# A change to a kernel

A Trainium2 kernel in raw Bass. Each change is traced through the code before it is run; then its result is given, and at the end why.

## The inputs

The reference program's inputs, by name, type and shape:

~~~text
L0_attn_x: float32 [2, 1024, 128]
L0_attn_W_qkv_v: float32 [32, 128]
L0_attn_W_qkv_u: float32 [384, 32]
L0_attn_W_o_v: float32 [32, 128]
L0_attn_W_o_u: float32 [128, 32]
L0_ffn_gate_w: float32 [128, 32]
L0_ffn_shared_gate_w: float32 [128, 256]
L0_ffn_shared_up_w: float32 [128, 256]
L0_ffn_shared_down_w: float32 [256, 128]
L0_ffn_routed_gate_w: float32 [32, 128, 256]
L0_ffn_routed_up_w: float32 [32, 128, 256]
L0_ffn_routed_down_w: float32 [32, 256, 128]
~~~

## The kernel

This version passes the check below. Parts that the changes do not touch are left out, as marked.

~~~python
from contextlib import ExitStack
import concourse.bass as bass
from concourse import mybir
F32 = mybir.dt.float32
BF16 = mybir.dt.bfloat16
I32 = mybir.dt.int32
U32 = mybir.dt.uint32
ALU = mybir.AluOpType
ACT = mybir.ActivationFunctionType
AX_X = mybir.AxisListType.X
P = 128
BANK = 512
TILES = 16
QUADS = TILES // 4
TOKENS = TILES * P
EXPERTS = 32
INNER = 256
WROW = 3 * INNER
SLOT_TILES = 48
ROW = P + 4
NOWHERE = 4 * TOKENS
EPS = 1e-5
HEADS = 16
HD = 8
SEQ = 1024
GH = 4
GROUPS = 2 * HEADS // GH
UNITS = 2 * GROUPS
CHUNKS = SEQ // P
QW = 512
STEPS = CHUNKS * GH
AHEAD = 6
MBLOCKS = GH * QW // P
Q_PARTS = (0, 0, 1, 1, 0, 2)
K_PARTS = (0, 1, 0, 1, 2, 0)
MROW = 96
SCALE = float(HD) ** -0.5
class Tally:
    def __init__(self, sem):
        self.sem, self.base, self.n = sem, 0, 0
    def done(self, ins):
        ins.then_inc(self.sem, 1)
        self.n += 1
        return self.base + self.n
def at_least(eng, sem, value):
    if not isinstance(value, int) or value > 0:
        eng.wait_ge(sem, value)
def build(nc, x_in, w_qkv_v, w_qkv_ut, w_o_v, w_o_ut, gate_w, sh_gate, sh_up, sh_down, r_gate, r_up, r_down, out):
    x_view = x_in.rearrange("b (t p) h -> p (b t) h", p=P)
    out_view = out.rearrange("b (t p) h -> p (b t) h", p=P)
    with ExitStack() as ctx:
        def sb(name, shape, dt=F32):
            return ctx.enter_context(nc.sbuf_tensor(name, shape, dt))
        def sem(name):
            return ctx.enter_context(nc.semaphore(name))
        rows_dram = [nc.dram_tensor(f"rows{n}", (SLOT_TILES * P, ROW), F32, kind="Internal").ap() for n in range(2)]
        y_dram = [nc.dram_tensor(f"y{n}", (TOKENS, P), F32, kind="Internal").ap() for n in range(2)]
        parts_dram = nc.dram_tensor("parts", (2, 3, 2 * P, SEQ), BF16, kind="Internal").ap()
        pair = [ctx.enter_context(nc.psum_tensor(f"pair{i}", [P, 2 * BANK], F32)) for i in range(2)]
        bank = [pair[i // 2][:, i % 2 * BANK:(i % 2 + 1) * BANK] for i in range(4)]
        bank += [ctx.enter_context(nc.psum_tensor(f"bank{i}", [P, BANK], F32))[:, :] for i in range(4, 8)]
        w_exp = sb("w_exp", [P, EXPERTS * WROW])
        w_sh = sb("w_sh", [P, WROW])
        gate_sb = sb("gate_sb", [P, EXPERTS])
# ... lines 65 to 68 left out
        w_qkv = sb("w_qkv", [P, 3 * P])
        w_out = sb("w_out", [P, P])
        xres = sb("xres", [P, TILES, P])
        xn = sb("xn", [P, TILES, ROW])
        xnT = sb("xnT", [P, TOKENS])
# ... lines 74 to 76 left out
        before = sb("before", [P, P], BF16)
# ... lines 78 to 88 left out
        rstd = sb("rstd", [P, TILES])
        newton = sb("newton", [P, TILES])
        shift = sb("shift", [P, TILES])
# ... lines 92 to 107 left out
        slot_token = sb("slot_token", [P, 8], I32)
        arena = sb("arena", [P, 8 * BANK])
        silu_sb = [arena[:, i * BANK:(i + 1) * BANK] for i in range(2)]
        h_sh = [[arena[:, (2 + 2 * i + c) * BANK:(3 + 2 * i + c) * BANK] for c in range(2)] for i in range(2)]
        h_sb = [arena[:, 6 * BANK + i * INNER:6 * BANK + (i + 1) * INNER] for i in range(2)]
        hT_sb = [arena[:, 7 * BANK + i * INNER:7 * BANK + (i + 1) * INNER] for i in range(2)]
        part_sb = [arena[:, i * 768:(i + 1) * 768].bitcast(BF16).rearrange("p (c t) -> p c t", c=3) for i in range(2)]
        rest_sb = [arena[:, (3 + i) * BANK:(4 + i) * BANK] for i in range(2)]
        prob = [arena[:, i * BANK:(i + 1) * BANK] for i in range(8)]
        arena2 = sb("arena2", [P, 2, CHUNKS, GH, 32])
        flat2 = arena2[:, :, :, :, :].rearrange("p a c h d -> p (a c h d)")
        hit = flat2[:, 0:512].rearrange("p (t e) -> p t e", e=EXPERTS)
        cand = flat2[:, 512:1024].rearrange("p (t e) -> p t e", e=EXPERTS)
        place = flat2[:, 1024:1536].rearrange("p (t e) -> p t e", e=EXPERTS)
# ... lines 122 to 125 left out
        v_all5 = v_all[:, :, :].rearrange("p g (c h d) -> p g c h d", c=CHUNKS, h=GH)
        q_stack = [sb(f"q_stack{i}", [P, 2, GH, QW], BF16) for i in range(2)]
        k_stack = [sb(f"k_stack{i}", [P, GH, SEQ], BF16) for i in range(2)]
# ... lines 129 to 138 left out
        stacks_cleared = sem("stacks_cleared")
# ... lines 140 to 148 left out
        xn_act_ready = sem("xn_act_ready")
        out_ready = sem("out_ready")
        xnT_ps = sem("xnT_ps")
        xnT_ready = sem("xnT_ready")
# ... lines 153 to 178 left out
        y_stored = [sem(f"y_stored{i}") for i in range(4)]
        stores_begun = sem("stores_begun")
        y_loaded = [sem(f"y_loaded{g}") for g in range(QUADS)]
        qk_ps = sem("qk_ps")
        part0_sb = sem("part0_sb")
        rest_ready = sem("rest_ready")
        part1_sb = sem("part1_sb")
        part2_sb = sem("part2_sb")
        parts_stored = [sem(f"parts_stored{i}") for i in range(2)]
        v_ps = sem("v_ps")
        v_sb = sem("v_sb")
        stack_loaded = [sem(f"stack_loaded{i}") for i in range(2)]
        vgrp_ready = sem("vgrp_ready")
        smax_ps = sem("smax_ps")
        smax_read = sem("smax_read")
        mparts_ready = sem("mparts_ready")
        mT_ps = sem("mT_ps")
        mT_ready = sem("mT_ready")
# ... lines 197 to 203 left out
        yT_ps = sem("yT_ps")
        yT_ready = sem("yT_ready")
        proj_ps = sem("proj_ps")
        stored = sem("stored")
        xn_tile = lambda t: xn[:, t, 0:P]
        quad = lambda g: slice(4 * g, 4 * g + 4)
        block = ctx.enter_context(nc.Block())
        @block.sync
        def _(sp):
            for g in range(QUADS):
                sp.dma_start(xres[:, quad(g), :], x_view[:, quad(g), :]).then_inc(x_loaded[g], 16)
            for dst, src in ((gate_sb[:, :], gate_w), (w_sh[:, 0:INNER], sh_gate), (w_sh[:, INNER:2 * INNER], sh_up),
                             (w_sh[:, 2 * INNER:].rearrange("p (c h) -> p c h", c=2), sh_down.rearrange("(c p) h -> p c h", p=P)),
                             (wv_sb[:, :], w_qkv_v), (wut_sb[:, :], w_qkv_ut), (wov_sb[:, :], w_o_v), (wout_sb[:, :], w_o_ut)):
                sp.dma_start(dst, src).then_inc(small_loaded, 16)
            sp.wait_ge(consts_ready, 1)
            def prefill(n):
                sp.dma_start(rows_dram[n].rearrange("(j p) r -> p j r", p=P),
                             empty_row[:, :].unsqueeze(1).broadcast_to([P, SLOT_TILES, ROW])).then_inc(prefilled[n], 16)
            prefill(0)
            w3 = w_exp[:, :].rearrange("p (e w) -> p e w", w=WROW)
            step = EXPERTS // 4
            for e in range(0, EXPERTS, step):
                sp.dma_start(w3[:, e:e + step, 0:INNER], r_gate[e:e + step].rearrange("e h i -> h e i")).then_inc(experts_loaded, 16)
                sp.dma_start(w3[:, e:e + step, INNER:2 * INNER], r_up[e:e + step].rearrange("e h i -> h e i")).then_inc(experts_loaded, 16)
                for c in range(2):
                    sp.dma_start(w3[:, e:e + step, 2 * INNER + c * P:2 * INNER + (c + 1) * P],
                                 r_down[e:e + step, c * P:(c + 1) * P, :].rearrange("e p h -> p e h")).then_inc(experts_loaded, 16)
            prefill(1)
            def ffn(n):
                sp.wait_ge(scattered, 16 * TILES * (n + 1))
                def load(j, r):
                    at_least(sp, xeT_ps, n * SLOT_TILES + j - 3)
                    at_least(sp, ids_done, n * SLOT_TILES + j - 3)
                    sp.dma_start(xe[r][:, :], rows_dram[n][bass.ds(j * P, P), :]).then_inc(xe_loaded[r], 16)
                for r in range(4):
                    load(r, r)
# ... lines 241 to 243 left out
                for i in range(4):
                    sp.wait_ge(y_stored[i], 4 * SLOT_TILES * (n + 1))
                y_view = y_dram[n].rearrange("(t p) h -> p t h", p=P)
                for g in range(QUADS):
                    sp.dma_start(y_back[:, quad(g), :], y_view[:, quad(g), :]).then_inc(y_loaded[g], 16)
            def attention():
                for i in range(8):
                    b, qk, half = i // 4, i // 2 % 2, i % 2
                    sp.wait_ge(part2_sb, i + 1)
                    sp.dma_start(parts_dram[qk, :, b * P:(b + 1) * P, half * BANK:(half + 1) * BANK].rearrange("c p t -> p c t"),
                                 part_sb[i % 2]).then_inc(parts_stored[i % 2], 16)
                def load_stacks(g, r):
                    for term in range(len(Q_PARTS)):
                        rows = slice(term * HD, (term + 1) * HD)
                        src = [parts_dram[qk, part, bass.ds(g * GH * HD, GH * HD), :].rearrange("(h d) t -> d h t", d=HD)
                               for qk, part in enumerate((Q_PARTS[term], K_PARTS[term]))]
                        for half in range(2):
                            sp.dma_start(q_stack[r][rows, half, :, :], src[0][:, :, half * QW:(half + 1) * QW]).then_inc(stack_loaded[r], 16)
                        sp.dma_start(k_stack[r][rows, :, :], src[1]).then_inc(stack_loaded[r], 16)
                def load_m(u):
                    half, r = u[1] % 2, u[1] // 2 % 2
                    sp.wait_ge(mT_ready, u[0] + 1)
                    for c in range(3):
                        dst = q_stack[r][MROW + c:MROW + c + 1, half, :, :].rearrange("o h t -> o (h t)")
                        src = mT[c * MBLOCKS:(c + 1) * MBLOCKS, :]
                        sp.dma_start(dst, src).then_inc(m_loaded[half], 16)
                sp.wait_ge(stacks_cleared, 1)
                for i in range(2):
                    sp.wait_ge(parts_stored[i], 32)
                load_stacks(0, 0)
                load_stacks(1, 1)
                for i in range(2):
                    sp.wait_ge(parts_stored[i], 64)
                load_m((0, 0))
                with sp.Fori(0, GROUPS // 2 - 1) as k:
                    for s in range(4):
                        load_m((4 * k + s + 1, s + 1))
                        if s % 2:
                            sp.wait_ge(pv_done, CHUNKS * (4 * k + s + 1))
                            load_stacks(2 * k + s // 2 + 2, s // 2)
                for s in range(3):
                    load_m((UNITS - 4 + s + 1, s + 1))
# ... lines 286 to 288 left out
            for g in range(QUADS):
                sp.wait_ge(out_ready, g + 1)
                sp.dma_start(out_view[:, quad(g), :], xres[:, quad(g), :]).then_inc(stored, 16)
            sp.wait_ge(stored, 16 * QUADS)
        @block.gpsimd
        def _(pool):
            own = Tally(pool_own)
            nc.gpsimd.memset(empty_row[:, 0:P], 0.0)
            nc.gpsimd.memset(empty_row[:, P:ROW].bitcast(I32), NOWHERE).then_inc(consts_ready, 1)
            nc.gpsimd.memset(identf[:, :], 0.0)
            nc.gpsimd.memset(identb[:, :], 0.0)
# ... lines 300 to 338 left out
            def attention():
                pool.wait_ge(xn_ready, QUADS + 1)
                nc.gpsimd.memset(mpart[:, :, :], 0.0)
                for i in range(2):
                    last = nc.gpsimd.memset(arena2[:, i], 0.0)
                pool.wait_ge(pool_own, own.done(last))
                def values(g, r):
                    src = v_all[:, bass.ds(g, 1), :].rearrange("p o (c h d) -> p (o c) h d", c=CHUNKS, h=GH)
                    nc.gpsimd.tensor_copy(v_grp[r][:, :, :, 0:HD + 1], src).then_inc(vgrp_ready, 1)
                def m_parts(u, half):
                    pool.wait_ge(smax_read, MBLOCKS * (u + 1))
                    at_least(pool, mT_ps, u)
                    m = rowmax[half][:, :]
                    zero = zeros[:, 0:MBLOCKS]
                    pool.wait_ge(pool_own, own.done(nc.gpsimd.tensor_tensor(mpart[:, 0, :], zero, m, ALU.subtract)))
                    pool.wait_ge(pool_own, own.done(nc.gpsimd.tensor_tensor(mrest[:, :], m, mpart[:, 0, :], ALU.add)))
                    pool.wait_ge(pool_own, own.done(nc.gpsimd.tensor_tensor(mpart[:, 1, :], zero, mrest[:, :], ALU.subtract)))
                    pool.wait_ge(pool_own, own.done(nc.gpsimd.tensor_tensor(mrest[:, :], mrest[:, :], mpart[:, 1, :], ALU.add)))
                    nc.gpsimd.tensor_tensor(mpart[:, 2, :], zero, mrest[:, :], ALU.subtract).then_inc(mparts_ready, 1)
                pool.wait_ge(v_sb, 4)
                values(0, 0)
                values(1, 1)
                m_parts(0, 0)
                per = 16
                start = own.n
                with pool.Fori(0, GROUPS // 2 - 1) as k:
                    own.base, own.n = start + k * per, 0
                    for s in range(4):
                        m_parts(4 * k + s + 1, (s + 1) % 2)
                        if s % 2:
                            pool.wait_ge(pv_done, 8 * (4 * k + s + 1))
                            values(2 * k + s // 2 + 2, s // 2)
                    assert own.n == per
                own.base, own.n = 0, start + per * (GROUPS // 2 - 1)
                for s in range(3):
                    m_parts(UNITS - 4 + s + 1, (s + 1) % 2)
# ... lines 375 to 378 left out
        def _(act):
            def transposed(use):
                act.wait_ge(var_ready, use + 1)
                nc.scalar.activation(std[:, :], var[:, :], ACT.Sqrt).then_inc(std_ready, 1)
                act.wait_ge(rstd_ready, use + 1)
                for g in range(QUADS + 1):
                    if g < QUADS:
                        for t in range(4 * g + 2, 4 * g + 4):
                            ins = nc.scalar.activation(xn_tile(t), xres[:, t, :], ACT.Identity, scale=rstd[:, t:t + 1],
                                                       bias=shift[:, t:t + 1])
                        ins.then_inc(xn_act_ready, 1)
                    if g:
                        act.wait_ge(xnT_ps, use * QUADS + g)
                        nc.scalar.activation(xnT[:, (g - 1) * BANK:g * BANK], bank[(g - 1) % 2], ACT.Copy).then_inc(xnT_ready, 1)
            def ffn(n):
                transposed(2 * n)
                act.wait_ge(top_ready, n + 1)
                nc.scalar.activation(escore[:, :], top[:, :], ACT.Exp, scale=-1.0).then_inc(escore_ready, 1)
                for i in range(2 * QUADS):
                    act.wait_ge(shg_ps, 8 * n + i + 1)
                    at_least(act, shh_sb, 8 * n + i - 1)
                    nc.scalar.activation(silu_sb[i % 2], bank[5 * (i % 2)][:, :], ACT.Silu).then_inc(shsilu_sb, 1)
                base = n * SLOT_TILES
                def x_out(j, r):
                    act.wait_ge(xeT_ps, base + j + 1)
                    at_least(act, gu_ps, base + j - 1)
                    nc.scalar.activation(xeT[r % 2][:, :], bank[5 + r % 2][:, 0:P], ACT.Copy).then_inc(xeT_sb, 1)
                def silu(j, r):
                    act.wait_ge(gu_ps, base + j + 1)
                    at_least(act, h_done, base + j - 1)
                    nc.scalar.activation(silu_sb[r % 2][:, 0:INNER], bank[r % 2][:, 0:INNER], ACT.Silu).then_inc(silu_done, 1)
                def y_out(j, r):
                    act.wait_ge(y_ps, base + j + 1)
                    at_least(act, y_stored[r % 4], 4 * (base + j - r % 4))
                    nc.scalar.activation(yb[r % 4][:, :], bank[(4, 7)[r % 2]][:, 0:P], ACT.Copy).then_inc(y_done, 1)
                act.wait_ge(shh_sb, 8 * (n + 1))
                x_out(0, 0)
                def turn(j, r):
# ... lines 417 to 426 left out
                for j in range(SLOT_TILES - 8, SLOT_TILES):
                    turn(j, j)
                for j in range(SLOT_TILES - 3, SLOT_TILES):
                    y_out(j, j)
            def attention():
                act.wait_ge(weights_ps, 1)
                nc.scalar.activation(w_qkv[:, :], bank[7][:, 0:3 * P], ACT.Copy)
                nc.scalar.activation(w_out[:, :], bank[7][:, 3 * P:4 * P], ACT.Copy).then_inc(weights_sb, 1)
                transposed(1)
                for i in range(8):
                    act.wait_ge(qk_ps, i + 1)
                    at_least(act, parts_stored[i % 2], 16 * (i // 2))
                    nc.scalar.activation(part_sb[i % 2][:, 0, :], bank[4 + i % 2][:, :], ACT.Copy).then_inc(part0_sb, 1)
                    act.wait_ge(rest_ready, i + 1)
                    nc.scalar.activation(part_sb[i % 2][:, 1, :], rest_sb[i % 2], ACT.Copy).then_inc(part1_sb, 1)
                def m_out(u):
                    act.wait_ge(mT_ps, u + 1)
                    if not (isinstance(u, int) and u == 0):
                        act.wait_ge(score_ps, STEPS * (u - 1) + 1)
                    nc.scalar.activation(mT[:, :], bank[7][0:3 * MBLOCKS, 0:P // 2].bitcast(BF16), ACT.Copy).then_inc(mT_ready, 1)
                def unit(u, s):
                    for c in range(CHUNKS):
                        for h in range(GH):
                            i = c * GH + h
                            act.wait_ge(score_ps, STEPS * u + i + 1)
                            at_least(act, pv_done, CHUNKS * u + c - 1)
                            nc.scalar.activation(prob[i % 8], bank[4 + i % 2][:, :], ACT.Exp, scale=SCALE).then_inc(prob_ready, 1)
                            if i == 3 and not (isinstance(u, int) and u == 0):
                                sums_out(u - 1)
                            if i == 26 and not (isinstance(u, int) and u == UNITS - 1):
                                m_out(u + 1)
                def sums_out(u):
                    act.wait_ge(pv_done, CHUNKS * (u + 1))
                    at_least(act, o_ps, u)
                    nc.scalar.activation(oT[:, :], bank[6], ACT.Copy).then_inc(oT_ready, 1)
                m_out(0)
                for i in range(2):
                    act.wait_ge(parts_stored[i], 64)
                for s in range(4):
                    unit(s, s)
                with act.Fori(1, GROUPS // 2 - 1) as k:
                    for s in range(4):
                        unit(4 * k + s, s)
                for s in range(4):
                    unit(UNITS - 4 + s, s)
                sums_out(UNITS - 1)
                for g in range(QUADS):
                    act.wait_ge(yT_ps, g + 1)
                    nc.scalar.activation(xnT[:, g * BANK:(g + 1) * BANK], bank[g % 2], ACT.Copy).then_inc(yT_ready, 1)
            ffn(0)
            attention()
            ffn(1)
        @block.vector
        def _(dve):
            own = Tally(dve_own)
            def after(ins):
                dve.wait_ge(dve_own, own.done(ins))
            def normalize(use):
                for g in range(QUADS):
                    rows = xres[:, quad(g), :]
                    if use == 2:
                        dve.wait_ge(proj_ps, g + 1)
                        ins = nc.vector.tensor_tensor(rows, rows, bank[4 + g].rearrange("p (t h) -> p t h", h=P), ALU.add)
                    elif use:
                        dve.wait_ge(y_loaded[g], 16 * ((use + 1) // 2))
                        ins = nc.vector.scalar_tensor_tensor(out=rows, in0=y_back[:, quad(g), :], scalar=0.5, in1=rows,
                                                             op0=ALU.mult, op1=ALU.add)
                        if use == 3:
                            ins.then_inc(out_ready, 1)
                if use == 3:
                    return
                if use:
                    after(ins)
                for t in range(TILES):
                    if use == 0 and t % 4 == 0:
                        dve.wait_ge(x_loaded[t // 4], 16)
                    ins = nc.vector.bn_stats(stats[:, t, :], xres[:, t, :])
                after(ins)
                for t in range(TILES):
                    ins = nc.vector.bn_aggr(mv[:, t, :], stats[:, t, :])
                after(ins)
                nc.vector.tensor_scalar(var[:, :], mv[:, :, 1], EPS, None, ALU.add).then_inc(var_ready, 1)
                dve.wait_ge(std_ready, use + 1)
                after(nc.vector.reciprocal(rstd[:, :], std[:, :]))
                after(nc.vector.tensor_tensor(newton[:, :], rstd[:, :], rstd[:, :], ALU.mult))
                after(nc.vector.tensor_tensor(newton[:, :], newton[:, :], var[:, :], ALU.mult))
                after(nc.vector.tensor_scalar(newton[:, :], newton[:, :], -0.5, 1.5, ALU.mult, ALU.add))
                after(nc.vector.tensor_tensor(rstd[:, :], rstd[:, :], newton[:, :], ALU.mult))
                nc.vector.scalar_tensor_tensor(out=shift[:, :], in0=mv[:, :, 0], scalar=-1.0, in1=rstd[:, :],
                                               op0=ALU.mult, op1=ALU.mult).then_inc(rstd_ready, 1)
                if use == 2:
                    dve.wait_ge(yT_ps, QUADS)
                for g in range(QUADS):
                    for t in range(4 * g, 4 * g + 2):
                        ins = nc.vector.tensor_scalar(xn_tile(t), xres[:, t, :], mv[:, t, 0:1], rstd[:, t:t + 1],
                                                      ALU.subtract, ALU.mult)
                    ins.then_inc(xn_ready, 1)
            def ffn(n):
                dve.wait_ge(consts_ready, 2)
                normalize(2 * n)
# ... lines 527 to 537 left out
                def sh_product(i):
                    dve.wait_ge(shsilu_sb, 8 * n + i + 1)
                    at_least(dve, shy_ps, 4 * n + i // 2 - 1)
                    nc.vector.tensor_tensor(h_sh[i // 2 % 2][i % 2], bank[1 + 5 * (i % 2)][:, :], silu_sb[i % 2],
                                            ALU.mult).then_inc(shh_sb, 1)
                def sh_add(q):
                    dve.wait_ge(shy_ps, 4 * n + q + 1)
                    nc.vector.scalar_tensor_tensor(out=xres[:, quad(q), :], in0=bank[7].rearrange("p (t h) -> p t h", h=P),
                                                   scalar=0.5, in1=xres[:, quad(q), :], op0=ALU.mult, op1=ALU.add)\
                        .then_inc(shy_added, 1)
# ... lines 548 to 582 left out
                def hT_out(j, r):
                    dve.wait_ge(hT_ps, base + j + 1)
                    at_least(dve, y_ps, base + j - 1)
                    nc.vector.tensor_copy(hT_sb[r % 2], bank[2 + r % 2][:, 0:INNER]).then_inc(hT_done, 1)
                def product(j, r):
                    dve.wait_ge(silu_done, base + j + 1)
                    at_least(dve, hT_ps, base + j - 1)
                    nc.vector.tensor_tensor(h_sb[r % 2], bank[r % 2][:, INNER:2 * INNER], silu_sb[r % 2][:, 0:INNER],
                                            ALU.mult).then_inc(h_done, 1)
                def ids(j, r):
                    dve.wait_ge(xe_loaded[r % 4], 4 * (base + j - r % 4) + 16)
                    at_least(dve, y_stored[r % 4], 4 * (base + j - r % 4) - 16)
                    nc.vector.tensor_copy(slot_token[:, r % 8:r % 8 + 1], xe[r % 4][:, P:P + 1].bitcast(I32)).then_inc(ids_done, 1)
# ... lines 596 to 607 left out
                for j in range(SLOT_TILES - 8, SLOT_TILES):
                    turn(j, j)
                for j in range(SLOT_TILES - 2, SLOT_TILES):
                    hT_out(j, j)
            def attention():
                normalize(1)
                def split(i):
                    dve.wait_ge(part0_sb, i + 1)
                    nc.vector.tensor_tensor(rest_sb[i % 2], bank[4 + i % 2][:, :], part_sb[i % 2][:, 0, :],
                                            ALU.subtract).then_inc(rest_ready, 1)
                    dve.wait_ge(part1_sb, i + 1)
                    dve.wait_ge(rest_ready, i + 1)
                    nc.vector.tensor_tensor(part_sb[i % 2][:, 2, :], rest_sb[i % 2], part_sb[i % 2][:, 1, :],
                                            ALU.subtract).then_inc(part2_sb, 1)
                def values_out(i):
                    dve.wait_ge(v_ps, i + 1)
                    b, c0 = i // 2, 4 * (i % 2)
                    src = bank[6 + i % 2][:, :].rearrange("p (c g h d) -> p g c h d", c=4, g=HEADS // GH, h=GH)
                    for g in range(HEADS // GH):
                        ins = nc.vector.tensor_copy(v_all5[:, b * GH + g, c0:c0 + 4, :, 0:HD], src[:, g])
                    ins.then_inc(v_sb, 1)
                dve.wait_ge(stacks_cleared, 1)
                for b in range(2):
                    for i in range(4 * b, 4 * b + 4):
                        split(i)
                    values_out(2 * b)
                    values_out(2 * b + 1)
                def row_max(u, m):
                    i = MBLOCKS * u[0] + m
                    dve.wait_ge(smax_ps, i + 1)
                    at_least(dve, mparts_ready, u[0] - 1)
                    nc.vector.tensor_reduce(rowmax[u[1] % 2][:, m:m + 1], pair[m % 2][:, :], AX_X, ALU.max).then_inc(smax_read, 1)
                def store_norm(u, b, g, half):
                    dve.wait_ge(o_ps, u + 1)
                    o = bank[7].rearrange("p (t h d) -> p t h d", t=4, h=GH)
# ... lines 643 to 649 left out
                def unit(u, s, b, g, first=False, last=9):
                    order = [((u + 1, s + 1), m) for m in range(AHEAD, MBLOCKS)] + [((u + 2, s + 2), m) for m in range(AHEAD)]
                    for i, (v, m) in enumerate(order):
                        if v[1] - s < last:
                            row_max(v, m)
                        if i == 5 and not first:
                            store_norm(u - 1, b, g, (s + 1) % 2)
# ... lines 657 to 682 left out
        def _(pe):
            pe.wait_ge(consts_ready, 2)
            def transposes(use, beside=None):
                for g in range(QUADS):
                    pe.wait_ge(xn_ready, use * QUADS + g + 1)
                    pe.wait_ge(xn_act_ready, use * QUADS + g + 1)
                    at_least(pe, xnT_ready, use * QUADS + g - 1)
                    for t in range(4):
                        ins = nc.tensor.transpose(bank[g % 2][:, t * P:(t + 1) * P], xn_tile(4 * g + t), identf[:, :])
                    ins.then_inc(xnT_ps, 1)
                    if beside and g:
                        beside(g - 1)
                if beside:
                    beside(QUADS - 1)
# ... lines 697 to 746 left out
                def x_transpose(j, r):
                    pe.wait_ge(xe_loaded[r % 4], 4 * (base + j - r % 4) + 16)
                    at_least(pe, xeT_sb, base + j - 1)
                    nc.tensor.transpose(bank[5 + r % 2][:, 0:P], xe[r % 4][:, 0:P], identf[:, :]).then_inc(xeT_ps, 1)
                def weights_of(j):
                    return pe.value_load(woff[0:1, bass.ds(j, 1)], min_val=0, max_val=(EXPERTS - 1) * WROW)
                def gate_up(j, r, e):
                    pe.wait_ge(xeT_sb, base + j + 1)
                    at_least(pe, h_done, base + j - 1)
                    nc.tensor.matmul(bank[r % 2][:, :], xeT[r % 2][:, :], w_exp[:, bass.ds(e, 2 * INNER)],
                                     start=True, stop=True).then_inc(gu_ps, 1)
# ... lines 758 to 796 left out
            def attention():
                pe.wait_ge(y_done, SLOT_TILES)
                nc.tensor.matmul(bank[7][:, 0:3 * P], wv_sb[:, :], wut_sb[:, :], start=True, stop=True)
                nc.tensor.matmul(bank[7][:, 3 * P:4 * P], wov_sb[:, :], wout_sb[:, :], start=True, stop=True).then_inc(weights_ps, 1)
                transposes(1)
                pe.wait_ge(weights_sb, 1)
                for b in range(2):
                    for i in range(4 * b, 4 * b + 4):
                        qk, half = i // 2 % 2, i % 2
                        pe.wait_ge(xnT_ready, QUADS + 2 * b + half + 1)
                        at_least(pe, rest_ready, i - 1)
                        nc.tensor.matmul(bank[4 + i % 2][:, :], w_qkv[:, qk * P:(qk + 1) * P],
                                         xnT[:, (2 * b + half) * BANK:(2 * b + half + 1) * BANK], start=True, stop=True).then_inc(qk_ps, 1)
                    for i in range(2 * b, 2 * b + 2):
                        at_least(pe, v_sb, i - 1)
                        for c in range(4):
                            t = 4 * i + c
                            ins = nc.tensor.matmul(bank[6 + i % 2][:, c * P:(c + 1) * P], xnT[:, t * P:(t + 1) * P],
                                                   w_qkv[:, 2 * P:3 * P], start=True, stop=True)
                        ins.then_inc(v_ps, 1)
                pe.wait_ge(v_sb, 4)
                pe.wait_ge(rest_ready, 8)
                def max_scores(u, m, part):
                    h, t, i = m // 4, m % 4, MBLOCKS * u[0] + m
                    r, half = u[1] // 2 % 2, u[1] % 2
                    if part == 0:
                        at_least(pe, smax_read, i - 1)
                    ins = nc.tensor.matmul(pair[m % 2][:, part * BANK:(part + 1) * BANK], q_stack[r][0:MROW, half, h, t * P:(t + 1) * P],
                                           k_stack[r][0:MROW, h, part * BANK:(part + 1) * BANK], start=True, stop=True)
                    if part == 1:
                        ins.then_inc(smax_ps, 1)
                def scores(u, s, i):
                    c, h, r, half = i // GH, i % GH, s // 2 % 2, s % 2
                    at_least(pe, prob_ready, STEPS * u + i - 1)
                    nc.tensor.matmul(bank[4 + i % 2][:, :], k_stack[r][:, h, c * P:(c + 1) * P],
                                     q_stack[r][:, half, h, :], start=True, stop=True).then_inc(score_ps, 1)
                def weigh(u, s, c):
                    pe.wait_ge(prob_ready, STEPS * u + GH * (c + 1))
                    if c == 0:
                        at_least(pe, oT_ready, u)
# ... lines 837 to 840 left out
                def o_transpose(u):
                    pe.wait_ge(oT_ready, u + 1)
                    at_least(pe, o_normed, u)
                    pe.wait_ge(mT_ready, UNITS if isinstance(u, int) and u + 2 > UNITS else u + 2)
                    for t in range(4):
                        ins = nc.tensor.transpose(bank[7][:, t * P:(t + 1) * P], oT[:, t * P:(t + 1) * P], identf[:, :])
                    ins.then_inc(o_ps, 1)
                def m_transpose(u):
                    pe.wait_ge(mparts_ready, u + 1)
                    at_least(pe, o_normed, u - 1)
                    nc.tensor.transpose(bank[7][:, 0:P // 2].bitcast(BF16),
                                        mpart[:, :, :].rearrange("p c m -> p (c m)"), identb[:, :]).then_inc(mT_ps, 1)
                def unit(u, s, quarter, first=False, last=9):
                    if s % 2 == 0:
                        pe.wait_ge(vgrp_ready, 2 * quarter + s // 2 + 1)
                    pe.wait_ge(m_loaded[s % 2], 48 * (2 * quarter + s // 2 + 1))
                    order = [((u + 1, s + 1), m) for m in range(AHEAD, MBLOCKS)] + [((u + 2, s + 2), m) for m in range(AHEAD)]
                    def values_before(c):
                        if c:
                            weigh(u, s, c - 1)
                        elif not first:
                            weigh(u - 1, s - 1 + 4, CHUNKS - 1)
                    for c in range(CHUNKS):
                        scores(u, s, GH * c)
                        scores(u, s, GH * c + 1)
                        if 2 * c == MBLOCKS - AHEAD and s % 2 == 0 and last > 2:
                            pe.wait_ge(stack_loaded[(s // 2 + 1) % 2], 16 * 18 * (quarter + (s + 2) // 4 + 1))
                        for v, m in order[2 * c:2 * c + 2]:
                            if v[1] - s < last:
                                max_scores(v, m, 0)
                                max_scores(v, m, 1)
                        if c == 6 and last > 1:
                            m_transpose(u + 1)
                        if last < 9 and order[2 * c][0][1] - s >= last:
                            values_before(c)
                        scores(u, s, GH * c + 2)
                        scores(u, s, GH * c + 3)
                        if not (last < 9 and order[2 * c][0][1] - s >= last):
                            values_before(c)
                        if c == 2 and not first:
                            o_transpose(u - 1)
                pe.wait_ge(stack_loaded[0], 16 * 18)
                for m in range(MBLOCKS):
                    for part in range(2):
                        max_scores((0, 0), m, part)
                for m in range(AHEAD):
                    for part in range(2):
                        max_scores((1, 1), m, part)
                    if m == 2:
                        m_transpose(0)
                for s in range(4):
                    unit(s, s, 0, first=(s == 0))
# ... lines 893 to 916 left out
_ORDER = ["x", "w_qkv_v", "w_qkv_ut", "w_o_v", "w_o_ut", "gate_w", "sh_gate", "sh_up", "sh_down", "r_gate", "r_up", "r_down"]
def kernel(L0_attn_x, L0_attn_W_qkv_v, L0_attn_W_qkv_u, L0_attn_W_o_v, L0_attn_W_o_u, L0_ffn_gate_w,
# ... lines 919 to 928 left out
    for name, a in zip(_ORDER, arrays):
        a = np.ascontiguousarray(a)
        given[f"in_{name}"] = a
        args.append(nc.dram_tensor(f"in_{name}", a.shape, mybir.dt.from_np(a.dtype), kind="ExternalInput").ap())
    out = nc.dram_tensor("out", given["in_x"].shape, F32, kind="ExternalOutput").ap()
# ... lines 934 to 936 left out
~~~

## The check

Each version is built for the chip and then run in the instruction-level simulator with its race detector on. The run must end, and the outputs must be finite and agree with the reference within bounds. A version can fail by a data race, a semaphore race, a deadlock, NaN or inf, wrong values, a read of memory that it has not written, or a refusal by the build. The simulator fills memory that was never written with NaN and refuses most reads of bytes that still belong to an earlier tile. The race detector takes semaphore waits and drains, with what follows from them, as order. Queue order serves between TensorE's matmuls and transposes, except in the row-tile case below; on another engine it does not order a compute instruction's write after an earlier compute instruction's read, whatever the distance. It also counts as data races, when nothing orders them, two engines on one PSUM bank and 32-partition quadrant, reads included; two matmuls from different row tiles of one tiling mode into one bank and quadrant; and two Pool instructions in which different Q7 cores both read or both write the same 16 partitions, the cores being counted from each operand's start partition. A wait on an engine's compute instruction covers its earlier compute instructions. Most reads of SBUF or PSUM bytes last written under another tensor's name are refused, padding included.

## Change 1, to the kernel above

~~~diff
--- before.py
+++ after.py
@@ -31,8 +31,7 @@
 STEPS = CHUNKS * GH
 AHEAD = 6
 MBLOCKS = GH * QW // P
-Q_PARTS = (0, 0, 1, 1, 0, 2)
-K_PARTS = (0, 1, 0, 1, 2, 0)
+Q_OF_K = (3, 2, 1)
 MROW = 96
 SCALE = float(HD) ** -0.5
 class Tally:
@@ -55,7 +54,8 @@
             return ctx.enter_context(nc.semaphore(name))
         rows_dram = [nc.dram_tensor(f"rows{n}", (SLOT_TILES * P, ROW), F32, kind="Internal").ap() for n in range(2)]
         y_dram = [nc.dram_tensor(f"y{n}", (TOKENS, P), F32, kind="Internal").ap() for n in range(2)]
-        parts_dram = nc.dram_tensor("parts", (2, 3, 2 * P, SEQ), BF16, kind="Internal").ap()
+        q_dram = nc.dram_tensor("q_parts", (3, 2 * P // GH, GH * SEQ), BF16, kind="Internal").ap()
+        k_dram = nc.dram_tensor("k_parts", (3, 2 * P, SEQ), BF16, kind="Internal").ap()
         pair = [ctx.enter_context(nc.psum_tensor(f"pair{i}", [P, 2 * BANK], F32)) for i in range(2)]
         bank = [pair[i // 2][:, i % 2 * BANK:(i % 2 + 1) * BANK] for i in range(4)]
         bank += [ctx.enter_context(nc.psum_tensor(f"bank{i}", [P, BANK], F32))[:, :] for i in range(4, 8)]
@@ -111,8 +111,8 @@
         h_sh = [[arena[:, (2 + 2 * i + c) * BANK:(3 + 2 * i + c) * BANK] for c in range(2)] for i in range(2)]
         h_sb = [arena[:, 6 * BANK + i * INNER:6 * BANK + (i + 1) * INNER] for i in range(2)]
         hT_sb = [arena[:, 7 * BANK + i * INNER:7 * BANK + (i + 1) * INNER] for i in range(2)]
-        part_sb = [arena[:, i * 768:(i + 1) * 768].bitcast(BF16).rearrange("p (c t) -> p c t", c=3) for i in range(2)]
-        rest_sb = [arena[:, (3 + i) * BANK:(4 + i) * BANK] for i in range(2)]
+        part_sb = [arena[:, i * 768:(i + 1) * 768].bitcast(BF16).rearrange("p (c t) -> p c t", c=3) for i in range(4)]
+        rest_sb = [arena[:, (6 + i) * BANK:(7 + i) * BANK] for i in range(2)]
         prob = [arena[:, i * BANK:(i + 1) * BANK] for i in range(8)]
         arena2 = sb("arena2", [P, 2, CHUNKS, GH, 32])
         flat2 = arena2[:, :, :, :, :].rearrange("p a c h d -> p (a c h d)")
@@ -182,11 +182,13 @@
         qk_ps = sem("qk_ps")
         part0_sb = sem("part0_sb")
         rest_ready = sem("rest_ready")
+        rest_pool_ready = sem("rest_pool_ready")
         part1_sb = sem("part1_sb")
         part2_sb = sem("part2_sb")
-        parts_stored = [sem(f"parts_stored{i}") for i in range(2)]
+        parts_stored = [sem(f"parts_stored{i}") for i in range(4)]
         v_ps = sem("v_ps")
         v_sb = sem("v_sb")
+        v_act_sb = sem("v_act_sb")
         stack_loaded = [sem(f"stack_loaded{i}") for i in range(2)]
         vgrp_ready = sem("vgrp_ready")
         smax_ps = sem("smax_ps")
@@ -207,6 +209,10 @@
         stored = sem("stored")
         xn_tile = lambda t: xn[:, t, 0:P]
         quad = lambda g: slice(4 * g, 4 * g + 4)
+        part_stores = lambda i: 1 if i // 2 % 2 else 3
+        v_bank = lambda i: bank[(2, 3, 6, 7)[i]]
+        values_src = lambda i: v_bank(i).rearrange("p (c g h d) -> p g c h d", c=4, g=HEADS // GH, h=GH)
+        values_dst = lambda i, g: v_all5[:, i // 2 * GH + g, 4 * (i % 2):4 * (i % 2) + 4, :, 0:HD]
         block = ctx.enter_context(nc.Block())
         @block.sync
         def _(sp):
@@ -247,19 +253,27 @@
                 for g in range(QUADS):
                     sp.dma_start(y_back[:, quad(g), :], y_view[:, quad(g), :]).then_inc(y_loaded[g], 16)
             def attention():
-                for i in range(8):
-                    b, qk, half = i // 4, i // 2 % 2, i % 2
+                def store_parts(i):
+                    b, half = i // 4, i % 2
                     sp.wait_ge(part2_sb, i + 1)
-                    sp.dma_start(parts_dram[qk, :, b * P:(b + 1) * P, half * BANK:(half + 1) * BANK].rearrange("c p t -> p c t"),
-                                 part_sb[i % 2]).then_inc(parts_stored[i % 2], 16)
+                    if i // 2 % 2:
+                        sp.dma_start(k_dram[:, b * P:(b + 1) * P, half * QW:(half + 1) * QW].rearrange("c p t -> p c t"),
+                                     part_sb[i % 4]).then_inc(parts_stored[i % 4], 16)
+                    else:
+                        for c in range(3):
+                            dst = q_dram[c, b * P // GH:(b + 1) * P // GH, half * GH * QW:(half + 1) * GH * QW]
+                            sp.dma_start(dst.rearrange("r (h t) -> r h t", t=QW), part_sb[i % 4][:, c, :])\
+                                .then_inc(parts_stored[i % 4], 16)
                 def load_stacks(g, r):
-                    for term in range(len(Q_PARTS)):
-                        rows = slice(term * HD, (term + 1) * HD)
-                        src = [parts_dram[qk, part, bass.ds(g * GH * HD, GH * HD), :].rearrange("(h d) t -> d h t", d=HD)
-                               for qk, part in enumerate((Q_PARTS[term], K_PARTS[term]))]
-                        for half in range(2):
-                            sp.dma_start(q_stack[r][rows, half, :, :], src[0][:, :, half * QW:(half + 1) * QW]).then_inc(stack_loaded[r], 16)
-                        sp.dma_start(k_stack[r][rows, :, :], src[1]).then_inc(stack_loaded[r], 16)
+                    row = 0
+                    for part, n in enumerate(Q_OF_K):
+                        rows = slice(row, row + n * HD)
+                        row += n * HD
+                        q = q_dram[0:n, bass.ds(g * HD, HD), :]
+                        k = k_dram[part, bass.ds(g * GH * HD, GH * HD), :].rearrange("(d h) t -> d (h t)", h=GH)
+                        sp.dma_start(q_stack[r][rows, :, :, :].rearrange("p a h t -> p (a h t)"), q).then_inc(stack_loaded[r], 16)
+                        sp.dma_start(k_stack[r][rows, :, :].rearrange("p h t -> p (h t)"),
+                                     k.unsqueeze(0).broadcast_to([n, HD, GH * SEQ])).then_inc(stack_loaded[r], 16)
                 def load_m(u):
                     half, r = u[1] % 2, u[1] // 2 % 2
                     sp.wait_ge(mT_ready, u[0] + 1)
@@ -267,13 +281,17 @@
                         dst = q_stack[r][MROW + c:MROW + c + 1, half, :, :].rearrange("o h t -> o (h t)")
                         src = mT[c * MBLOCKS:(c + 1) * MBLOCKS, :]
                         sp.dma_start(dst, src).then_inc(m_loaded[half], 16)
+                for i in range(4):
+                    store_parts(i)
                 sp.wait_ge(stacks_cleared, 1)
-                for i in range(2):
-                    sp.wait_ge(parts_stored[i], 32)
+                for i in range(4):
+                    sp.wait_ge(parts_stored[i], 16 * part_stores(i))
                 load_stacks(0, 0)
                 load_stacks(1, 1)
-                for i in range(2):
-                    sp.wait_ge(parts_stored[i], 64)
+                for i in range(4, 8):
+                    store_parts(i)
+                for i in range(4):
+                    sp.wait_ge(parts_stored[i], 32 * part_stores(i))
                 load_m((0, 0))
                 with sp.Fori(0, GROUPS // 2 - 1) as k:
                     for s in range(4):
@@ -355,10 +373,26 @@
                     pool.wait_ge(pool_own, own.done(nc.gpsimd.tensor_tensor(mpart[:, 1, :], zero, mrest[:, :], ALU.subtract)))
                     pool.wait_ge(pool_own, own.done(nc.gpsimd.tensor_tensor(mrest[:, :], mrest[:, :], mpart[:, 1, :], ALU.add)))
                     nc.gpsimd.tensor_tensor(mpart[:, 2, :], zero, mrest[:, :], ALU.subtract).then_inc(mparts_ready, 1)
-                pool.wait_ge(v_sb, 4)
+                def rest(i):
+                    pool.wait_ge(part0_sb, i + 1)
+                    nc.gpsimd.tensor_tensor(rest_sb[i % 2], rest_sb[i % 2], part_sb[i % 4][:, 0, :],
+                                            ALU.subtract).then_inc(rest_pool_ready, 1)
+                def part2(i):
+                    pool.wait_ge(part1_sb, i + 1)
+                    nc.gpsimd.tensor_tensor(part_sb[i % 4][:, 2, :], rest_sb[i % 2], part_sb[i % 4][:, 1, :],
+                                            ALU.subtract).then_inc(part2_sb, 1)
+                for i in range(4):
+                    part2(i)
+                pool.wait_ge(v_sb, 2)
                 values(0, 0)
                 values(1, 1)
+                for i in (4, 6):
+                    rest(i)
+                    rest(i + 1)
+                    part2(i)
+                    part2(i + 1)
                 m_parts(0, 0)
+                pool.wait_ge(v_act_sb, 2)
                 per = 16
                 start = own.n
                 with pool.Fori(0, GROUPS // 2 - 1) as k:
@@ -383,10 +417,9 @@
                 act.wait_ge(rstd_ready, use + 1)
                 for g in range(QUADS + 1):
                     if g < QUADS:
-                        for t in range(4 * g + 2, 4 * g + 4):
-                            ins = nc.scalar.activation(xn_tile(t), xres[:, t, :], ACT.Identity, scale=rstd[:, t:t + 1],
-                                                       bias=shift[:, t:t + 1])
-                        ins.then_inc(xn_act_ready, 1)
+                        t = 4 * g + 3
+                        nc.scalar.activation(xn_tile(t), xres[:, t, :], ACT.Identity, scale=rstd[:, t:t + 1],
+                                             bias=shift[:, t:t + 1]).then_inc(xn_act_ready, 1)
                     if g:
                         act.wait_ge(xnT_ps, use * QUADS + g)
                         nc.scalar.activation(xnT[:, (g - 1) * BANK:g * BANK], bank[(g - 1) % 2], ACT.Copy).then_inc(xnT_ready, 1)
@@ -430,15 +463,42 @@
                     y_out(j, j)
             def attention():
                 act.wait_ge(weights_ps, 1)
-                nc.scalar.activation(w_qkv[:, :], bank[7][:, 0:3 * P], ACT.Copy)
+                for part in range(2):
+                    nc.scalar.activation(w_qkv[:, part * P:(part + 1) * P].rearrange("p (g d h) -> p g h d", g=HEADS // GH, h=GH),
+                                         bank[7][:, part * P:(part + 1) * P].rearrange("p (g h d) -> p g h d", h=GH, d=HD), ACT.Copy)
+                nc.scalar.activation(w_qkv[:, 2 * P:3 * P], bank[7][:, 2 * P:3 * P], ACT.Copy)
                 nc.scalar.activation(w_out[:, :], bank[7][:, 3 * P:4 * P], ACT.Copy).then_inc(weights_sb, 1)
                 transposed(1)
-                for i in range(8):
+                def part0(i):
                     act.wait_ge(qk_ps, i + 1)
-                    at_least(act, parts_stored[i % 2], 16 * (i // 2))
-                    nc.scalar.activation(part_sb[i % 2][:, 0, :], bank[4 + i % 2][:, :], ACT.Copy).then_inc(part0_sb, 1)
-                    act.wait_ge(rest_ready, i + 1)
-                    nc.scalar.activation(part_sb[i % 2][:, 1, :], rest_sb[i % 2], ACT.Copy).then_inc(part1_sb, 1)
+                    if i >= 4:
+                        act.wait_ge(parts_stored[i % 4], 16 * part_stores(i))
+                        act.wait_ge(part2_sb, i - 1)
+                        nc.scalar.activation(rest_sb[i % 2], bank[4 + i % 4][:, :], ACT.Copy)
+                    nc.scalar.activation(part_sb[i % 4][:, 0, :], bank[4 + i % 4][:, :], ACT.Copy).then_inc(part0_sb, 1)
+                def part1(i):
+                    if i < 4:
+                        act.wait_ge(rest_ready, i + 1)
+                    else:
+                        act.wait_ge(rest_pool_ready, i - 3)
+                    nc.scalar.activation(part_sb[i % 4][:, 1, :], rest_sb[i % 2], ACT.Copy).then_inc(part1_sb, 1)
+                part0(0)
+                for i in range(1, 4):
+                    part0(i)
+                    part1(i - 1)
+                part1(3)
+                for i in (4, 6):
+                    part0(i)
+                    part0(i + 1)
+                    part1(i)
+                    part1(i + 1)
+                act.wait_ge(stacks_cleared, 1)
+                for i in range(2, 4):
+                    act.wait_ge(v_ps, i + 1)
+                    src = values_src(i)
+                    for g in range(HEADS // GH):
+                        ins = nc.scalar.activation(values_dst(i, g), src[:, g], ACT.Copy)
+                    ins.then_inc(v_act_sb, 1)
                 def m_out(u):
                     act.wait_ge(mT_ps, u + 1)
                     if not (isinstance(u, int) and u == 0):
@@ -460,8 +520,8 @@
                     at_least(act, o_ps, u)
                     nc.scalar.activation(oT[:, :], bank[6], ACT.Copy).then_inc(oT_ready, 1)
                 m_out(0)
-                for i in range(2):
-                    act.wait_ge(parts_stored[i], 64)
+                for i in range(4):
+                    act.wait_ge(parts_stored[i], 32 * part_stores(i))
                 for s in range(4):
                     unit(s, s)
                 with act.Fori(1, GROUPS // 2 - 1) as k:
@@ -517,7 +577,7 @@
                 if use == 2:
                     dve.wait_ge(yT_ps, QUADS)
                 for g in range(QUADS):
-                    for t in range(4 * g, 4 * g + 2):
+                    for t in range(4 * g, 4 * g + 3):
                         ins = nc.vector.tensor_scalar(xn_tile(t), xres[:, t, :], mv[:, t, 0:1], rstd[:, t:t + 1],
                                                       ALU.subtract, ALU.mult)
                     ins.then_inc(xn_ready, 1)
@@ -611,27 +671,18 @@
                     hT_out(j, j)
             def attention():
                 normalize(1)
-                def split(i):
+                for i in range(4):
                     dve.wait_ge(part0_sb, i + 1)
-                    nc.vector.tensor_tensor(rest_sb[i % 2], bank[4 + i % 2][:, :], part_sb[i % 2][:, 0, :],
+                    at_least(dve, part2_sb, i - 1)
+                    nc.vector.tensor_tensor(rest_sb[i % 2], bank[4 + i % 4][:, :], part_sb[i % 4][:, 0, :],
                                             ALU.subtract).then_inc(rest_ready, 1)
-                    dve.wait_ge(part1_sb, i + 1)
-                    dve.wait_ge(rest_ready, i + 1)
-                    nc.vector.tensor_tensor(part_sb[i % 2][:, 2, :], rest_sb[i % 2], part_sb[i % 2][:, 1, :],
-                                            ALU.subtract).then_inc(part2_sb, 1)
-                def values_out(i):
+                dve.wait_ge(stacks_cleared, 1)
+                for i in range(2):
                     dve.wait_ge(v_ps, i + 1)
-                    b, c0 = i // 2, 4 * (i % 2)
-                    src = bank[6 + i % 2][:, :].rearrange("p (c g h d) -> p g c h d", c=4, g=HEADS // GH, h=GH)
+                    src = values_src(i)
                     for g in range(HEADS // GH):
-                        ins = nc.vector.tensor_copy(v_all5[:, b * GH + g, c0:c0 + 4, :, 0:HD], src[:, g])
+                        ins = nc.vector.tensor_copy(values_dst(i, g), src[:, g])
                     ins.then_inc(v_sb, 1)
-                dve.wait_ge(stacks_cleared, 1)
-                for b in range(2):
-                    for i in range(4 * b, 4 * b + 4):
-                        split(i)
-                    values_out(2 * b)
-                    values_out(2 * b + 1)
                 def row_max(u, m):
                     i = MBLOCKS * u[0] + m
                     dve.wait_ge(smax_ps, i + 1)
@@ -800,22 +851,25 @@
                 nc.tensor.matmul(bank[7][:, 3 * P:4 * P], wov_sb[:, :], wout_sb[:, :], start=True, stop=True).then_inc(weights_ps, 1)
                 transposes(1)
                 pe.wait_ge(weights_sb, 1)
-                for b in range(2):
-                    for i in range(4 * b, 4 * b + 4):
-                        qk, half = i // 2 % 2, i % 2
-                        pe.wait_ge(xnT_ready, QUADS + 2 * b + half + 1)
-                        at_least(pe, rest_ready, i - 1)
-                        nc.tensor.matmul(bank[4 + i % 2][:, :], w_qkv[:, qk * P:(qk + 1) * P],
-                                         xnT[:, (2 * b + half) * BANK:(2 * b + half + 1) * BANK], start=True, stop=True).then_inc(qk_ps, 1)
-                    for i in range(2 * b, 2 * b + 2):
-                        at_least(pe, v_sb, i - 1)
-                        for c in range(4):
-                            t = 4 * i + c
-                            ins = nc.tensor.matmul(bank[6 + i % 2][:, c * P:(c + 1) * P], xnT[:, t * P:(t + 1) * P],
-                                                   w_qkv[:, 2 * P:3 * P], start=True, stop=True)
-                        ins.then_inc(v_ps, 1)
-                pe.wait_ge(v_sb, 4)
-                pe.wait_ge(rest_ready, 8)
+                def project_qk(i):
+                    b, qk, half = i // 4, i // 2 % 2, i % 2
+                    pe.wait_ge(xnT_ready, QUADS + 2 * b + half + 1)
+                    at_least(pe, rest_ready, i - 3)
+                    nc.tensor.matmul(bank[4 + i % 4][:, :], w_qkv[:, qk * P:(qk + 1) * P],
+                                     xnT[:, (2 * b + half) * BANK:(2 * b + half + 1) * BANK], start=True, stop=True).then_inc(qk_ps, 1)
+                def project_v(i):
+                    for c in range(4):
+                        t = 4 * i + c
+                        ins = nc.tensor.matmul(v_bank(i)[:, c * P:(c + 1) * P], xnT[:, t * P:(t + 1) * P],
+                                               w_qkv[:, 2 * P:3 * P], start=True, stop=True)
+                    ins.then_inc(v_ps, 1)
+                for i in range(4):
+                    project_qk(i)
+                project_v(0)
+                project_v(1)
+                for i in range(4, 8):
+                    project_qk(i)
+                pe.wait_ge(v_sb, 2)
                 def max_scores(u, m, part):
                     h, t, i = m // 4, m % 4, MBLOCKS * u[0] + m
                     r, half = u[1] // 2 % 2, u[1] % 2
@@ -864,7 +918,7 @@
                         scores(u, s, GH * c)
                         scores(u, s, GH * c + 1)
                         if 2 * c == MBLOCKS - AHEAD and s % 2 == 0 and last > 2:
-                            pe.wait_ge(stack_loaded[(s // 2 + 1) % 2], 16 * 18 * (quarter + (s + 2) // 4 + 1))
+                            pe.wait_ge(stack_loaded[(s // 2 + 1) % 2], 16 * 6 * (quarter + (s + 2) // 4 + 1))
                         for v, m in order[2 * c:2 * c + 2]:
                             if v[1] - s < last:
                                 max_scores(v, m, 0)
@@ -879,10 +933,14 @@
                             values_before(c)
                         if c == 2 and not first:
                             o_transpose(u - 1)
-                pe.wait_ge(stack_loaded[0], 16 * 18)
+                pe.wait_ge(stack_loaded[0], 16 * 6)
                 for m in range(MBLOCKS):
                     for part in range(2):
                         max_scores((0, 0), m, part)
+                    if m in (8, 9):
+                        pe.wait_ge(part0_sb, m - 1)
+                        project_v(m - 6)
+                pe.wait_ge(v_act_sb, 2)
                 for m in range(AHEAD):
                     for part in range(2):
                         max_scores((1, 1), m, part)
~~~

### Trace

1. The diff, hunk by hunk.
 - Constants: `Q_PARTS`/`K_PARTS` become `Q_OF_K = (3, 2, 1)`.
 - DRAM: `parts_dram` becomes `q_dram` (3, 64, 4096) and `k_dram` (3, 256, 1024).
 - Arena: `part_sb` has 4 buffers, `rest_sb` moves to arena banks 6 and 7.
 - Semaphores: `rest_pool_ready`, `v_act_sb`, and four `parts_stored`. Helpers: `part_stores`, `v_bank` (2, 3, 6, 7), `values_src`, `values_dst`.
 - SP: new stores, new stack loads (6 DMAs), loads issued between the two halves of stores.
 - Pool: `rest`, `part2`, waits on `v_sb` 2 and `v_act_sb` 2.
 - ACT: normalizes one tile per quad, writes `w_qkv` permuted, `part0`/`part1`, copies values 2 and 3.
 - DVE: three tiles per quad, subtracts for i<4, values 0 and 1.
 - PE: qk banks 4..7, values in banks 2, 3, 6, 7, waits of 16*6.

2. Do the terms survive? Old pairs (q,k): 00, 01, 10, 11, 02, 20. New: k0 with q 0,1,2; k1 with q 0,1; k2 with q 0. The set is the same; rows 24+16+8 = 48, below `MROW`.

3. Does the permutation agree with DRAM? The `w_qkv` output view "p (g d h) -> p g h d" puts head g*4+h, dim d at column 32g+4d+h. Both sides are [P,4,4,8]. The projection's partition p therefore gives r = p//4 = 8g+d, h = p%4. The q store sends [128,512] to "r h t" rows b*32..b*32+31, so row 32b+8g+d holds [half][h][t]. `q_stack` is (a h t) with 4096 per row, and `bass.ds(g * HD, HD)` picks the 8 rows. For k, rows 32g + 4d + h are read as "(d h) t -> d (h t)": h steps 1024 and t has 1024, so the merge is exact. Agreement on both sides.

4. Are those DMA shapes legal? The SBUF sides are [128,512] and [24,4096] views, with partitions only in dim 0, as the Trainium skill's DMA page demands. Unequal shapes with equal counts occur in the unchanged `load_m` ([16,128] into [1,2048]). Counts: 32*4*512 = 128*512; 3*8*4096 = 24*4096. A repeated source by `broadcast_to` is allowed; destinations name each element once.

5. Arena overlap: 4*768 = 3072 words = 6 banks, `rest_sb` at 3072..4095, total 4096 words. No overlap. FFN leftovers there (`h_sh`, `h_sb`, `hT_sb`, `silu_sb`): the first ACT write waits `qk_ps` 1, whose PE instruction follows `y_done` 48 and thereby h_done, hT_done and the PE reads.

6. Split for i = 0..3. ACT `part0(0)` reads bank 4; DVE waits `part0_sb` i+1, then writes rest. At i=2 it waits `part2_sb` 1, meaning Pool has read `rest_sb[0]`, itself after ACT's `part1(0)`. At i=3 it waits 2. `part1(i)` waits `rest_ready` i+1; Pool `part2(i)` waits `part1_sb` i+1. Every hand-over has a wait.

7. Split for i = 4..7. `part0(4)` waits `parts_stored[0]` 48 (three q stores) and `part2_sb` 3, so old `rest_sb[0]` (i=2) is read. It writes rest, then part 0; the increment on the second covers the first. Pool `rest(4)` in place, `rest_pool_ready` 1, ACT `part1(4)` waits i-3 = 1, Pool `part2(4)` waits `part1_sb` 5, which also orders Pool's own rest write before its read. `part0(6)` waits `part2_sb` 5, `part0(7)` 6. Pool's write of part 2 in slot 0 comes after ACT's store wait, transitively. Pool operands all start at partition 0, in SBUF.

8. Can `parts_stored` be a semaphore race? Slot 0 reaches 48 only by store 0; store 4 needs `part2_sb` 5, which lies behind ACT's wait for 48, and SP's own wait for 48 precedes it in program order. Slot 2: 16, then 32, with store 6 behind ACT's wait at `part0(6)`. Finals are 96, 96, 32, 32, matching `32 * part_stores(i)`. The waits are unambiguous.

9. PSUM for qk. i=4 reuses bank 4 after `rest_ready` 1; i=7 reuses bank 7 after 4, the new total. DVE's read followed ACT's. Bank 7's weights are protected by `weights_sb`. Banks 2 and 3 for values 0 and 1: the FFN reader was `hT_out`, ahead of y_ps and `y_done` 48. `pe.wait_ge(v_sb, 2)` then precedes the first `pair` write.

10. Values 2 and 3. At m=8 PE waits `part0_sb` 7, so ACT has read bank 6 twice for i=6; at m=9 it waits 8, bank 7. DVE's old reads of those banks fall under `rest_ready` 3 and 4. xnT through quad 3 was waited at `project_qk(6)`/(7) (b=1, half 0 and 1). ACT copies after `v_ps` 3 and 4; PE waits `v_act_sb` 2 before `m_transpose(0)` writes bank 7 and before `weigh` writes bank 6. Bank 4/5 scores of unit 0 have `part0_sb` 8 behind them. This closes the removed `rest_ready` 8.

11. Is there a cycle? PE at m=8 needs `part0(6)`, which needs Pool `part2(4)`; Pool is past `v_sb` 2, which needs only DVE after `project_v(1)` and `stacks_cleared`. Pool's `m_parts(0, 0)`, needing 16 row maxima, comes after `part2(7)`. ACT's wait for `v_ps` 3 needs m=8, whose maxima DVE serves after its two copies. SP's stores 0..3 precede its waits, and stores 4..7 need no stack on another engine. The increment of `stacks_cleared` is in lines left out; the old DVE waited for it before its first split, so it could not depend on later work. The order is acyclic.

12. Values consumers. Pool's `values(0,0)` and (1,1) read b=0 groups, all from values 0 and 1 (`v_sb` 2). Groups 4..7 come from ACT; Pool waits `v_act_sb` 2 before the Fori. Concurrent ACT writes touch groups 4..7 only. ACT waits `stacks_cleared` like DVE before writing `v_all`. ACT operands have three free dims.

13. Stack loads: early loads g=0,1 read q rows 0..15 and k rows 0..63 of b=0, with stores 0..3 complete (48, 48, 16, 16). Stores 4..7 write rows 32..63 and 128..255. Later loads follow the full waits. The count is 3 parts times 2 = 6 DMAs, so 96 per load; both PE waits use 16*6.

14. Normalization: DVE writes tiles 4g..4g+2, ACT 4g+3, all 16 covered, one increment each per quad. Tile 4g+2 moving to DVE meets the same waits as tile 4g (`yT_ps` at use 2, `y_loaded` at use 1).

15. Prob over arena: ACT waits all four `parts_stored`; slot 3 at 32 implies `part2_sb` 8, so `rest_sb` is finished. Four semaphores are added; the total is partly left out, against the 256 on the core, of which some are reserved.

16. Weighing: no fault was found. The riskiest new access is PE writing bank 6 in `project_v(2)` amid max scores, closed by `pe.wait_ge(part0_sb, m - 1)` with `v_act_sb` 2 behind it. Residual doubt lies in the builder's treatment of the reshaped DMAs. The forecast is a pass.

Verdict before the run: it passes the check (chance of passing: 84 in 100).

### Result

The version passed the check.

## Why change 1 passed

A near version failed with a data race:

~~~text
RaceCondition: Single-core race (core 0)
WRITE(arena) without proper synchronization with prior op READ(arena) which is Pool instruction #97, but this WRITE is only synchronized with Pool instructions through #96.
Prior Instruction I-561 :  PL TensorTensor wait:S[part1_sb]>=3 out=[dt.bfloat16@arena_set+4096:[[8192, 128], [1, 512]]] in=[dt.float32@arena_set+3072:[[4096, 128], [1, 512]], dt.bfloat16@arena_set+3584:[[8192, 128], [1, 512]]] op=AluOpType.subtract  update:S[part2_sb]++1
[cut]
~~~

From that version to this one:

~~~diff
--- before.py
+++ after.py
@@ -474,6 +474,5 @@
                     if i >= 4:
                         act.wait_ge(parts_stored[i % 4], 16 * part_stores(i))
-                        if i >= 6:
-                            act.wait_ge(part2_sb, i - 1)
+                        act.wait_ge(part2_sb, i - 1)
                         nc.scalar.activation(rest_sb[i % 2], bank[4 + i % 4][:, :], ACT.Copy)
                     nc.scalar.activation(part_sb[i % 4][:, 0, :], bank[4 + i % 4][:, :], ACT.Copy).then_inc(part0_sb, 1)
~~~

The tightest place is the reuse of `rest_sb[0]` at i = 4. ACT now writes it itself with `nc.scalar.activation(rest_sb[i % 2], bank[4 + i % 4][:, :], ACT.Copy)`, while Pool's `part2(2)` may still be reading it. The line that keeps it right is `act.wait_ge(part2_sb, i - 1)`: 3 at i = 4 covers `part2(2)`, 4 at i = 5 covers `part2(3)`, and 5 and 6 cover i = 6 and 7.

The near version had this wait only for i >= 6. Its message names the earlier read, I-561: it waits `part1_sb` >= 3, reads fp32 `arena` at 3072, which is `rest_sb[0]`, and writes bf16 at 4096, which is slot 2, part 2. That is `part2(2)`, Pool #97. The message does not name the writer; likely it is the ACT copy at i = 4.

The remaining waits reach only #96. `parts_stored[0]` at 48 implies `part2_sb` 1. `part1(3)` waits `rest_ready` 4, and DVE's subtract at i = 3 waited `part2_sb` 2, so `part2(1)` is covered and `part2(2)` is not.

The deciding rule is in the check's text and the message: a write on one engine needs a semaphore path from another engine's earlier read. The skill's overview likewise says that engines synchronize only through semaphores.

On a chip. No chip run of this version is shown, and a pass in the simulator leaves that open.

The trace in hindsight. Step 7 decided it: "`part0(4)` waits `parts_stored[0]` 48 (three q stores) and `part2_sb` 3, so old `rest_sb[0]` (i=2) is read" is exactly the order whose absence the near run reports. Step 16 ranked bank 6 in `project_v(2)` as the riskiest access instead; its waits hold as traced, but the near failure lay in the arena. Step 11 inferred from the old DVE wait that `stacks_cleared` comes early, its increment being in left-out lines, and step 15 left the semaphore total open. The pass settles both for the build and simulator, together with step 16's doubt about the reshaped DMAs.

To carry over. When a change moves the rewrite of a rotating scratch buffer to another engine, check for each reuse, the first included, that the new writer waits on the last reader of that very buffer; a completed store of a different buffer may cover only an earlier instruction of that reader.
